# A change to a kernel

A Trainium2 kernel in raw Bass. Each change is traced through the code before it is run; then its result is given, and at the end why.

## The inputs

From the reference program:

~~~python
kernel_name = 'mk_xattn_seq_d4_seqx_r4_3a11d9'
~~~

The reference program's inputs, by name, type and shape:

~~~text
x: float32 [8, 112, 512]
ctx_1024: float32 [8, 375, 256]
pos_1xS: int32 [1, 112]
mask_BxS_ik0: int32 [8, 112]
mask_BxS2_bk0: bool [8, 375]
L0_xattn_ln_in_w: float32 [512]
L0_xattn_ln_post_attn_w: float32 [512]
L0_xattn_ln_post_cross_w: float32 [512]
L0_xattn_v_qkv: float32 [512, 1536]
L0_xattn_l_qkv: float32 [512, 1536]
L0_xattn_v_dense: float32 [512, 512]
L0_xattn_l_dense: float32 [512, 512]
L0_xattn_cq_w: float32 [512, 256]
L0_xattn_ckv_w: float32 [256, 512]
L0_xattn_cdense_w: float32 [256, 512]
L0_xattn_v_gate: float32 [512, 1376]
L0_xattn_v_up: float32 [512, 1376]
L0_xattn_v_down: float32 [1376, 512]
L0_xattn_l_gate: float32 [512, 1376]
L0_xattn_l_up: float32 [512, 1376]
L0_xattn_l_down: float32 [1376, 512]
L1_xattn_ln_q_g: float32 [512]
L1_xattn_ln_q_b: float32 [512]
L1_xattn_Wq: float32 [512, 1024]
L1_xattn_Wkv: float32 [256, 2048]
L1_xattn_Wo: float32 [1024, 512]
L1_xattn_attn_gate: float32 [1]
L1_xattn_ln_ff_g: float32 [512]
L1_xattn_ln_ff_b: float32 [512]
L1_xattn_W1: float32 [512, 2048]
L1_xattn_W2: float32 [2048, 512]
L1_xattn_ff_gate: float32 [1]
L2_xattn_W_mem: float32 [512, 256]
L2_xattn_W_gate: float32 [512, 1024]
L2_xattn_b_gate: float32 [512]
L2_xattn_norm_w: float32 [512]
L3_xattn_ln_q_g: float32 [512]
L3_xattn_ln_q_b: float32 [512]
L3_xattn_Wq: float32 [512, 1024]
L3_xattn_Wkv: float32 [256, 2048]
L3_xattn_Wo: float32 [1024, 512]
L3_xattn_attn_gate: float32 [1]
L3_xattn_ln_ff_g: float32 [512]
L3_xattn_ln_ff_b: float32 [512]
L3_xattn_W1: float32 [512, 2048]
L3_xattn_W2: float32 [2048, 512]
L3_xattn_ff_gate: float32 [1]
~~~

## The kernel

This version passes the check below. Parts that the changes do not touch are left out, as marked.

~~~python
from contextlib import ExitStack
import concourse.bass as bass
from concourse import mybir
F32 = mybir.dt.float32
F32R = mybir.dt.float32r
U8 = mybir.dt.uint8
I32 = mybir.dt.int32
ALU = mybir.AluOpType
ACT = mybir.ActivationFunctionType
AX_X = mybir.AxisListType.X
P = 128
SCRATCH = 1024
B, S, D = 8, 112, 512
T = B * S
HALF = T // 2
BPH = B // 2
KD = D // P
S2, CC, KEYS = 375, 256, 125
KC = CC // P
CH = S2 // KEYS
NH = 16
ITILES = 11
INNER = 1024
FF = 2048
BLOCKS = 8
SLOT = BLOCKS * P
RAW_RING = 3
RING = 4
BIG = 3.4028234663852886e38
LAG = 2
NPROB = 6
NMASK = 4
NTURN = 5
POOL = 3
STORED = [("qk", 8), ("v", 4), ("dense", 4), ("kv0", 1), ("cq", 1), ("cdense", 1), ("gu", 22), ("down", 11),
          ("kv1", 4), ("Wq1", 4), ("Wo1", 4), ("kv3", 4), ("ff1", 16), ("mem", 1), ("memT", 1), ("gate", 4),
          ("Wq3", 4), ("Wo3", 4), ("ff3", 16)]
STORED0 = {}
N_STORED = 0
for _name, _n in STORED:
    STORED0[_name] = N_STORED
    N_STORED += _n
PLAIN = {"mem", "memT", "gate"}
ETILES = 2 * ITILES
def mlp_chunks():
    out = []
    for i in range(ETILES):
        out.append(("gu", i))
        if i % 2:
            out.append(("down", i // 2))
    return out
def uses(name):
    n = dict(STORED)[name]
    if name == "gu":
        return [(half, m, c) for half in range(2) for m, c in mlp_chunks()]
    if name in ("ff1", "ff3", "gate"):
        return [(half, name, c) for half in range(2) for c in range(n)]
    return [(0, name, c) for c in range(n)]
def batches(kind, *bs):
    return [(0, kind, b) for b in bs]
def per_batch(L):
    out = []
    for b in range(2, B):
        out += [(0, f"q{L}", 2 * b - 2), (0, f"ctx{L}", b), (0, f"q{L}", 2 * b - 1)]
    return out + batches(f"q{L}", 2 * B - 2, 2 * B - 1)
def with_kv1(chunks):
    out = list(chunks)
    for c, u in enumerate(uses("kv1")):
        out.insert(out.index((1, "gu", 4 + 4 * c)), u)
    return out
WORK = (uses("qk") + uses("v") + batches("ctx0", 0, 1) + uses("dense") + uses("kv0") + uses("cq") + batches("mcross", 0, 1) +
        [u for b in range(2, B) for u in ((0, "ctx0", b), (0, "mcross", b))] + uses("cdense") + with_kv1(uses("gu")) +
        batches("ctx1", 0, 1) + uses("Wq1") + batches("q1", 0, 1) + uses("Wo1") + per_batch(1) + uses("kv3") +
        uses("ff1") + uses("mem") + uses("memT") + uses("gate") +
        batches("ctx3", 0, 1) + uses("Wq3") + batches("q3", 0, 1) + uses("Wo3") + per_batch(3) + uses("ff3"))
MASKINGS = ("mcross",)
USES = [u for u in WORK if u[1] not in ("q1", "q3") + MASKINGS]
USES_OF = {name: uses(name) for name in ("kv0", "kv1", "kv3")}
USE_NO = {u: n for n, u in enumerate(USES)}
SPLITS = [u for u in WORK if u[1] not in PLAIN and u[1] not in MASKINGS]
SPLIT_NO = {u: n for n, u in enumerate(SPLITS)}
RING_USES = [u for u in SPLITS if u[1][:2] not in ("kv", "ct", "q1", "q3")]
RING_NO = {u: n for n, u in enumerate(RING_USES)}
VECS = ["L0_xattn_ln_in_w", "L0_xattn_ln_post_cross_w", "L0_xattn_ln_post_attn_w",
        "L1_xattn_ln_q_g", "L1_xattn_ln_q_b", "L1_xattn_ln_ff_g", "L1_xattn_ln_ff_b",
        "L2_xattn_norm_w", "L2_xattn_b_gate",
        "L3_xattn_ln_q_g", "L3_xattn_ln_q_b", "L3_xattn_ln_ff_g", "L3_xattn_ln_ff_b"]
C_ID, C_MEAN, C_ROT, C_COS, C_SIN, C_CAUSAL, C_POS, C_EVEN, C_ODD, C_H4, C_H8, C_END = (
    0, 128, 256, 384, 512, 640, 752, 753, 754, 755, 759, 767)
NORMS = [("rms", "L0_xattn_ln_in_w", None, 1e-6), ("rms", "L0_xattn_ln_post_cross_w", None, 1e-6),
         ("rms", "L0_xattn_ln_post_attn_w", None, 1e-6),
         ("ln", "L1_xattn_ln_q_g", "L1_xattn_ln_q_b", 1e-5), ("ln", "L1_xattn_ln_ff_g", "L1_xattn_ln_ff_b", 1e-5),
         ("rms", "L2_xattn_norm_w", None, 1e-6),
         ("ln", "L3_xattn_ln_q_g", "L3_xattn_ln_q_b", 1e-5), ("ln", "L3_xattn_ln_ff_g", "L3_xattn_ln_ff_b", 1e-5)]
S_PART = {"s": range(KD), "s0": range(2), "s1": range(2, KD)}
LATE = (1, 2)
X_PART = {"x": range(KD), "x0": range(1), "x1": range(1, 2), "x2": range(2, 3), "x3": range(3, KD)}
class PoolPlan:
    def __init__(self):
        self.n = 0
        self.count = {"act": 0, "dve": 0}
        self.tiles = {}
        self.order = []
        self.bank = []
        self.banks = list(range(POOL))
        self.last = {}
    def use(self, banks):
        self.banks = list(banks)
    def add(self, key, who):
        self.count[who] += 1
        self.bank.append(self.banks[0])
        self.banks = self.banks[1:] + self.banks[:1]
        self.tiles[key] = (self.n, who, self.count[who])
        self.order.append((who, self.count[who]))
        self.n += 1
        return self.n - 1
class Attention:
    def __init__(self, name, nh, nk, group, outgroup, mask, k_heads, v_heads, sem):
        self.name, self.nh, self.nk, self.group, self.outgroup, self.mask = name, nh, nk, group, outgroup, mask
        self.chunks = 1 if nk <= P else CH
        self.kw = nk // self.chunks
        self.steps = B * nh
        self.k_heads, self.v_heads = k_heads, v_heads
        self.k_slots = 3 if mask == "keys" else 2
# ... lines 125 to 140 left out
def build(nc, xT, ctxF, ctxK, kmask, tt, ttT, pos, walls, vecs, gates, consts, outT):
    ctx = ExitStack()
    with ctx:
        place = [SCRATCH + 128]
        def at(name, shape, dt, offset):
            return nc.alloc_sbuf_tensor_at(name, shape, dt, offset=offset)
        def sb(name, shape, dt=F32):
            size = 1 if dt == U8 else 4
            for d in shape[1:]:
                size *= d
            offset = place[0]
            place[0] += -(-size // 32) * 32
            return at(name, shape, dt, offset)
        def sem(name):
            return ctx.enter_context(nc.semaphore(name))
# ... lines 156 to 210 left out
        kk2 = sb("kk2", [P, 2, 376], F32R)
        cst = sb("cst", [P, C_END])
        vec = sb("vec", [P, len(VECS), KD])
        cosT = sb("cosT", [P, S])
# ... lines 215 to 240 left out
        psum = ctx.enter_context(nc.psum_tensor("psum", [P, 8, 512], F32))
        def pool_bank(n):
            return psum[:, plan.bank[n], :]
        def s_bank(a, s):
            return psum[0:S, (3, 4, 1, 2)[s % a.s_banks], :]
        def t_bank(g):
            return psum[:, 5 + g % 2, :]
        pv_bank = psum[:, 7, :]
        ident = cst[:, C_ID:C_ID + P]
        mean_w = cst[:, C_MEAN:C_MEAN + P]
        rot_w = cst[:, C_ROT:C_ROT + P]
        causal = cst[0:S, C_CAUSAL:C_CAUSAL + S]
        raw_in = [sem(f"raw_in{i}") for i in range(RAW_RING)]
        split_h = sem("split_h")
# ... lines 255 to 282 left out
        chain = sem("chain")
# ... lines 284 to 293 left out
        centred = sem("centred")
        att_self = Attention("self", NH, S, 4, 4, "causal", 0, 0, sem)
        att_c0 = Attention("cross0", NH, S2, 1, 8, None, 8, 16, sem)
        att_1 = Attention("cross1", NH, S2, 1, 4, "keys", 2, 4, sem)
        att_2 = Attention("memory", 1, S2, 1, 1, None, 0, 0, sem)
        att_3 = Attention("cross3", NH, S2, 1, 4, "keys", 2, 4, sem)
        ATT = {"0": att_c0, "1": att_1, "3": att_3}
# ... lines 301 to 308 left out
        def norm_done(eng, nn, half, k=KD - 1):
            eng.wait_ge(normed, turn_of[nn, half] * KD + k + 1)
        def tile_done(eng, key):
            _, who, count = plan.tiles[key]
            eng.wait_ge(emptied[who], count)
        def hcols(half):
            return slice(half * HALF, (half + 1) * HALF)
        def bcols(b):
            return slice(b * S, (b + 1) * S)
        def by_half(ms, mpc, hooks):
            seq = []
            for half in range(2):
                for m in range(ms):
                    seq.append(("tile", half, m, m // mpc))
                    seq += hooks.get((half, m), [])
            return seq
        def qk_order(hooks):
            seq = []
            for group in range(2):
                for half in range(2):
                    for m in range(4 * group, 4 * group + 4):
                        seq.append(("tile", half, m, m))
                        seq += hooks.get((group, half, m), [])
            return seq
        def spread(nn, half, first):
            at_ = dict(s0=3, s1=4, v=5, r=6, f0=7, f1=8, f2=9, f3=10, f4=11)
            if NORMS[nn][0] == "ln":
                at_.update(a=1, m=2)
            at_ = dict(sorted(at_.items(), key=lambda e: e[1]))
            return parts(nn, half, **{p: (first, m) for p, m in at_.items()})
        def parts(nn, half, **at_):
            out = {}
            for p, key in at_.items():
                out.setdefault(key, []).append(("norm", nn, half, p))
            return out
        def both(*hooks):
            out = {}
            for h in hooks:
                for key, v in h.items():
                    out[key] = out.get(key, []) + v
            return out
        SEQ = {
            "qk": [("norm", 0, 0, "s"), ("norm", 0, 0, "v"), ("table",), ("norm", 0, 0, "f")] + qk_order(parts(0, 1, s=(0, 0, 0), v=(0, 0, 1), f=(0, 0, 1))),
            "dense": by_half(4, 1, parts(1, 0, x=(0, 3), v=(1, 1), f=(1, 2))),
            "cq": [("norm", 1, 1, "x")] + by_half(2, 2, parts(1, 1, v=(0, 1), f=(0, 1))),
# ... lines 354 to 373 left out
        MLPS = ["mlp", "ff1", "ff3"]
        HIDDEN = {"mlp": ETILES, "ff1": 16, "ff3": 16}
        hid0 = {"mlp": 0, "ff1": 2 * ETILES, "ff3": 2 * ETILES + 32}
        def hid_no(name, half, m):
            return hid0[name] + half * HIDDEN[name] + m
        def mlp_out(name, half):
            return (MLPS.index(name) * 2 + half) * KD
        X_OF_NORM = {1: "dense", 2: "cdense", 3: "mlp", 4: "Wo1", 7: "Wo3"}
        def x_ready(eng, nn, half, k):
# ... lines 383 to 394 left out
        def x_whole(eng, nn, half):
            if nn == 0:
                x_ready(eng, nn, half, 0)
            else:
                x_ready(eng, nn, half, KD - 1)
        def norm_src(nn):
            return fused if nn == 5 else x
        RAW = [("qk",) + it[1:3] for it in SEQ["qk"] if it[0] == "tile"]
        def projected(a, s):
            if not a.k_heads:
                return []
            first = {att_c0: -4}.get(a, 1)
            second = {att_c0: -1}.get(a, 2)
            if s == -1:
                return [("K", i, 0) for i in range(a.k_slots - 1)] + ([("V", 0, 0), ("V", 0, 1)] if second < 0 else [])
            out = []
            if s % a.k_heads == 0:
                out.append(("K", s // a.k_heads + a.k_slots - 1, 0))
            for part, shift in enumerate((first, second)):
                if (s - shift) % a.v_heads == 0:
                    out.append(("V", (s - shift) // a.v_heads, part))
            return [u for u in out if u[1] < a.steps // (a.k_heads if u[0] == "K" else a.v_heads)]
        def keys_of(a, i):
            return kk[:, i % a.k_slots] if i % a.k_slots < 2 else kk2
        def head_of(a, s):
            h = s % a.nh
            return h // 8 * 8 + (0, 2, 4, 6, 1, 3, 5, 7)[h % 8] if a is att_c0 else h
        block = ctx.enter_context(nc.Block())
        @block.tensor
        def _(pe):
            def begin_tile(key, who):
                n = plan.add(key, who)
                bank_free(plan.bank[n])
                plan.last[plan.bank[n]] = n
                return n
            def bank_free(bank):
                if bank in plan.last:
                    w, count = plan.order[plan.last[bank]]
                    pe.wait_ge(emptied[w], count)
            def product(out, pairs):
                for i, (lhsT, rhs) in enumerate(pairs):
                    last = nc.tensor.matmul(out, lhsT, rhs, start=(i == 0), stop=(i == len(pairs) - 1))
                return last
            def product3(out, quads):
                n = len(quads)
                for i, (ah, al, bh, bl) in enumerate(quads):
                    nc.tensor.matmul(out, ah, bh, start=(i == 0), stop=False)
                    nc.tensor.matmul(out, ah, bl, start=False, stop=False)
                    last = nc.tensor.matmul(out, al, bh, start=False, stop=(i == n - 1))
                return last
            def product3_early(out, quads, nn, half):
                n = len(quads)
                for i, (ah, al, bh, bl) in enumerate(quads):
                    pe.wait_ge(nhigh, split_turn[nn, half] * KD + i + 1)
                    nc.tensor.matmul(out, ah, bh, start=(i == 0), stop=False)
                    nc.tensor.matmul(out, al, bh, start=False, stop=False)
                for i, (ah, al, bh, bl) in enumerate(quads):
                    norm_done(pe, nn, half, i)
                    last = nc.tensor.matmul(out, ah, bl, start=False, stop=(i == n - 1))
                return last
            def chunk(name, c, use=0):
                u = (use, name, c)
                if name in PLAIN:
                    n = USE_NO[u]
                    pe.wait_ge(raw_in[n % RAW_RING], 16 * (n // RAW_RING + 1))
                    return raw[:, n % RAW_RING, :]
                n = RING_NO[u]
                pe.wait_ge(split_l, SPLIT_NO[u] + 1)
                return wh[:, n % RING, :], wl[:, n % RING, :]
            def norm_part(nn, half, part):
                kind = NORMS[nn][0]
                if part == "m":
                    n = begin_tile(("mean", nn, half), "dve")
                    pe.wait_ge(summed_up, sum_no[nn, half, "m"])
                    nc.tensor.matmul(pool_bank(n)[:, 0:HALF], mean_w, total[:, :], start=True, stop=True)\
                        .then_inc(tile_ready, 1)
                elif part == "v":
                    n = begin_tile(("var", nn, half), "act")
                    pe.wait_ge(summed_up, sum_no[nn, half, "v"])
                    nc.tensor.matmul(pool_bank(n)[:, 0:HALF], mean_w, total[:, :], start=True, stop=True)\
                        .then_inc(tile_ready, 1)
            qk_seen = [0]
            def tables():
                pe.wait_ge(onehot_done, 1)
                for i, c in enumerate((C_COS, C_SIN)):
                    n = begin_tile(("table", i), "act")
                    nc.tensor.matmul(pool_bank(n)[:, 0:S], cst[0:S, c:c + P], onehot[:, :],
                                     start=True, stop=True).then_inc(tile_ready, 1)
            def stage(name, rhs_of, nblocks, who, mpc, ready=None, nn=None, items=None, only=None):
                seq = SEQ[name]
                first_of = {}
                for j, it in enumerate(seq):
                    if it[0] == "tile":
                        first_of.setdefault(it[1], j)
                key = (lambda it: (it[1], it[3])) if name == "gate" else (lambda it: (0, it[3]))
                last_use = {key(it): j for j, it in enumerate(seq) if it[0] == "tile"}
                for j in items or range(len(seq)):
                    it = seq[j]
                    if it[0] == "norm":
                        norm_part(*it[1:])
                        continue
                    if it[0] == "table":
                        tables()
                        continue
                    _, half, m, c = it
                    use, _c = key(it)
                    w = chunk(name, c, use)
                    first = first_of[half] == j
                    if ready and (first or name in PLAIN):
                        ready(half, m)
                    for e in range(len(who)) if only is None else [only]:
                        n = begin_tile((name, half, m, e) if len(who) > 1 else (name, half, m), who[e])
                        out = pool_bank(n)[:, 0:HALF]
                        base = ((m % mpc) * len(who) + e) * nblocks
                        blk = [slice((base + i) * P, (base + i + 1) * P) for i in range(nblocks)]
                        if name in PLAIN:
                            last = product(out, [(w[:, blk[i]], rhs_of(half, i)) for i in range(nblocks)])
                        else:
                            quads = [(w[0][:, blk[i]], w[1][:, blk[i]], *rhs_of(half, i)) for i in range(nblocks)]
                            if nn is not None and first and e == 0:
                                last = product3_early(out, quads, nn, half)
                            else:
                                last = product3(out, quads)
                        last.then_inc(tile_ready, 1)
                    if name == "qk":
                        if qk_seen[0] >= 1:
                            rotate(qk_seen[0] - 1)
                        qk_seen[0] += 1
                    if last_use[key(it)] == j and only in (None, len(who) - 1):
                        chunk_last[(use, name, c)] = (tile_ready, plan.n)
            def mlp(name, nn):
                nt = HIDDEN[name]
                def down(half, i):
                    g = hid_no(name, half, i)
                    if name == "mlp":
                        u = (half, "down", i // 2)
                        base = (i % 2) * KD
                        done_with = i % 2 == 1
                    else:
                        u = (half, name, i)
                        base = KD
                        done_with = True
                    w = chunk(u[1], u[2], u[0])
                    if i == 0 and mlp_out(name, half):
# ... lines 539 to 541 left out
                    for m in range(KD):
                        blk = slice((base + m) * P, (base + m + 1) * P)
                        out = psum[:, 4 + m, 0:HALF]
                        nc.tensor.matmul(out, w[0][:, blk], ah, start=(i == 0), stop=False)
                        nc.tensor.matmul(out, w[0][:, blk], al, start=False, stop=False)
                        last = nc.tensor.matmul(out, w[1][:, blk], ah, start=False, stop=(i == nt - 1))
                    last.then_inc(acc_step, 1)
                    if done_with:
                        chunk_last[u] = (acc_step, g + 1)
                items = SEQ[name]
                for j, it in enumerate(items):
# ... lines 553 to 555 left out
                    _, half, m, _c = it
                    w = chunk("gu" if name == "mlp" else name, m, half)
                    src = [(nh_[:, k, hcols(half)], nl_[:, k, hcols(half)]) for k in range(KD)]
                    for e in range(2 if name == "mlp" else 1):
# ... lines 560 to 567 left out
                    if name == "mlp":
                        chunk_last[(half, "gu", m)] = (tile_ready, plan.n)
                    if m >= 1:
                        down(half, m - 1)
                    if m == nt - 1:
                        down(half, m)
            def project(a, kind, i, part):
# ... lines 575 to 577 left out
                L = a.name[-1]
# ... lines 579 to 597 left out
            def scores(a, s):
                b, h = s // a.nh, s % a.nh
                if h == 0:
                    if a is att_self:
                        pe.wait_ge(rope_done, 16)
                    elif a is att_2:
                        pe.wait_ge(ctx2_in[b % 2], 16 * (b // 2 + 1))
                        tile_done(pe, ("mem", 1, 1))
                    elif a is att_c0:
                        pe.wait_ge(laid_out, b + 1)
                if a.mask == "keys" and s % 8 == 0:
                    pe.wait_ge(split_l, SPLIT_NO[0, "q" + a.name[-1], s // 8] + 1)
                if a.k_heads and s % a.k_heads == 0:
                    tile_done(pe, (a.name, "K", s // a.k_heads, 0))
                if a is att_2:
                    if s >= 2:
                        pe.wait_ge(a.exped, s - 1)
                    product(s_bank(a, s)[:, 0:a.nk], [(hw[:, k, bcols(b)], ctxb[:, b % 2, k, 0:S2]) for k in range(KC)])\
                        .then_inc(a.scored, 1)
                    return
                if s >= a.s_banks:
                    if a is att_c0:
                        pe.wait_ge(a.exped, s - a.s_banks + 2)
                    else:
                        pe.wait_ge(a.maxed, s)
                elif a is att_c0:
                    for bank in (3, 4) if s == 0 else (1, 2, 5, 6, 7):
                        bank_free(bank)
                wide = a.nk + a.nk % 2
                passes = [(0, 0), (0, 1), (1, 0)] if a.k_heads else [(0, 0)]
                for n, (i, j) in enumerate(passes):
                    for t in (s, s + 1):
                        h = head_of(a, t)
                        if a is att_self:
                            rows = slice(32 * (h % 4), 32 * (h % 4) + 32)
                            q, k = qT[rows, h // 4, bcols(b)], kT[rows, h // 4, bcols(b)]
                        elif a is att_c0:
                            rows = slice(32 * (h % 8 // 2), 32 * (h % 8 // 2) + 32)
                            q, k = qmx[rows, b % 2, i, h // 8, h % 2, :], keys_of(a, s // 8)[rows, j, :]
                        else:
                            rows = slice(64 * (h % 2), 64 * (h % 2) + 64)
                            q, k = (qd, ql)[i][rows, s // 8 % 2, h // 2 % 4, :], keys_of(a, s // 2)[rows, j, :]
                        last = nc.tensor.matmul(s_bank(a, t)[:, 0:wide], q, k, start=(n == 0), stop=(n == len(passes) - 1))
                        if n == len(passes) - 1:
                            last.then_inc(a.scored, 1)
            def turn(a, s):
                g = s // a.group
                pe.wait_ge(a.exped if a is att_c0 else a.scaled, s + 1)
                if g >= 2 and s % a.group == 0:
                    pe.wait_ge(a.probs_out, g - 1)
                for c in range(a.chunks):
                    o = (s % a.group + c) * S
                    last = nc.tensor.transpose(t_bank(g)[0:a.kw, o:o + S],
                                               probs[s % NPROB][:, c * a.kw:(c + 1) * a.kw], ident[0:S, 0:S])
                last.then_inc(a.turned, 1)
            def weigh(a, u):
                s0 = u * a.quad
                b, h0 = s0 // a.nh, s0 % a.nh
                p = s0 // a.outgroup
                pe.wait_ge(a.probs_out, (u + 1) * a.quad // a.group)
                if a is att_self and h0 == 0:
                    tile_done(pe, ("vproj", b, 1))
                if a.v_heads and s0 % a.v_heads == 0:
                    tile_done(pe, (a.name, "V", s0 // a.v_heads, 1))
                if s0 % a.outgroup == 0 and p >= 1:
                    pe.wait_ge(a.out, p)
                if a is att_c0:
                    pe.wait_ge(a.recip, u + 1)
                    nc.tensor.transpose(pv_bank[:, (2 + u % 2) * S:(3 + u % 2) * S],
                                        rexp[:, u % 2].rearrange("p h n -> p (h n)"), ident[0:S, 0:S])
                if a is att_2:
                    pe.wait_ge(ctxt_in[b % 4], 16 * (b // 4 + 1))
                    pT = probsT[s0 % NTURN]
                    for e in range(KC):
                        last = product(pv_bank[:, e * S:(e + 1) * S],
                                       [(ctxt[0:KEYS, b % 4, c * CC + e * P:c * CC + (e + 1) * P], pT[0:KEYS, c * S:(c + 1) * S])
                                        for c in range(CH)])
                    last.then_inc(a.summed, 1)
                    return
                if a is att_self:
                    pT = probsT[u % NTURN]
                    for j in range(4):
                        h = h0 + j
                        last = nc.tensor.matmul(pv_bank[32 * j:32 * j + 32, 0:S], vS[:, b, 32 * h:32 * h + 32],
                                                pT[0:S, j * S:(j + 1) * S], start=True, stop=True)
                    last.then_inc(a.summed, 1)
                    return
                for pair in ((0, 1, 2, 3),) if a is att_c0 else ((0, 1), (2, 3)):
                    for c in range(CH):
                        for i in pair:
                            h = head_of(a, s0 + i)
                            pT = probsT[(s0 + i) % NTURN][0:KEYS, c * S:(c + 1) * S]
                            if a is att_c0:
                                o, w, ov, col = 32 * (h // 2 % 4), 32, 32 * (h // 2), h % 2
                            else:
                                o, w, ov, col = 64 * (h % 2), 64, 64 * (h % 4), h // 2 % 2
                            slot = s0 // a.v_heads % 2
                            last = nc.tensor.matmul(pv_bank[o:o + w, col * S:(col + 1) * S],
                                                    v1[0:KEYS, slot, c, ov:ov + w], pT,
                                                    start=(c == 0), stop=(c == CH - 1))
                last.then_inc(a.summed, 1)
            def values(b, e, k):
                if k == 0:
                    begin_tile(("vproj", b, e), ("act", "dve")[e])
                n = plan.n - 1
                h_, l_ = chunk("v", 2 * e + k // 2)
                cols = slice((k % 2) * D, (k % 2) * D + D)
                out = pool_bank(n)[0:S, :]
                high, low = nh_[:, k, bcols(b)], nl_[:, k, bcols(b)]
                nc.tensor.matmul(out, high, h_[:, cols], start=(k == 0), stop=False)
                nc.tensor.matmul(out, high, l_[:, cols], start=False, stop=False)
                last = nc.tensor.matmul(out, low, h_[:, cols], start=False, stop=(k == KD - 1))
                if k == KD - 1:
                    last.then_inc(tile_ready, 1)
                    if b == B - 1:
                        for c in (2 * e, 2 * e + 1):
                            chunk_last[(0, "v", c)] = (tile_ready, plan.n)
            def attention(a):
                pairs, wide = a.steps // a.pair, a.quad // a.pair
                for n in range(pairs + LAG + 2):
                    heads = range(a.pair * n, a.pair * n + a.pair)
                    if n < pairs:
                        scores(a, heads[0])
                        for s in heads:
                            for unit in projected(a, s):
                                project(a, *unit)
                            if a is att_self and s % 2 == 0 and s // NH + 1 < B:
                                values(s // NH + 1, s % NH // 8, s % 8 // 2)
                        if a is att_self and n >= pairs - 8:
                            i = n - (pairs - 8)
                            dense(items=[i // 2], only=i % 2)
                    if 0 <= n - LAG < pairs:
                        for s in heads:
                            turn(a, s - LAG * a.pair)
                    w = n - LAG - 1
                    if 0 <= w < pairs and w % wide == wide - 1:
                        weigh(a, w // wide)
            pe.wait_ge(cst_in, 16)
            def nhl(half, i):
                return nh_[:, i, hcols(half)], nl_[:, i, hcols(half)]
            def rotate(i):
                pe.wait_ge(raw_qk, i + 1)
                n = begin_tile(("rot", i), "dve")
                nc.tensor.matmul(pool_bank(n)[:, 0:HALF], rot_w, scr[:, i % 2, :],
                                 start=True, stop=True).then_inc(tile_ready, 1)
            def dense(items, only=None):
                stage("dense", nhl, KD, ("dve", "dve"), 1, items=items, only=only,
                      ready=lambda half, m: pe.wait_ge(att_self.out, att_self.steps // 8 * (half + 1)))
            stage("qk", nhl, KD, ("dve", "dve"), 1, nn=0)
            rotate(len(RAW) - 1)
            for e in range(2):
                for k in range(KD):
                    values(0, e, k)
            attention(att_self)
            pe.wait_ge(att_self.out, att_self.steps // 4)
            plan.use(range(8))
            dense(items=range(4, len(SEQ["dense"])))
            for unit in projected(att_c0, -1):
                project(att_c0, *unit)
            stage("cq", nhl, KD, ("dve",), 2, nn=1)
            plan.use([0])
            attention(att_c0)
            pe.wait_ge(att_c0.exped, att_c0.steps)
            plan.use(range(POOL + 1))
            stage("cdense", nhl, KC, ("dve",), 4, ready=lambda half, m: pe.wait_ge(att_c0.out, att_c0.steps // 16 * (half + 1)))
            mlp("mlp", 2)
            plan.use(range(POOL))
            bank_free(POOL)
            for L, a, nq, nf in ((1, att_1, 3, 4), (3, att_3, 6, 7)):
                for unit in projected(a, -1):
                    project(a, *unit)
                stage(f"Wq{L}", nhl, KD, ("act",), 2, nn=nq)
                attention(a)
                stage(f"Wo{L}", lambda half, i: (oh8[:, i, hcols(half)], ol8[:, i, hcols(half)]), 8, ("dve",), 1,
                      ready=lambda half, m, a=a: pe.wait_ge(a.out, a.steps // a.outgroup // 2 * (half + 1)))
                mlp(f"ff{L}", nf)
                if L == 1:
                    stage("mem", lambda half, i: x[:, i, hcols(half)], KD, ("act",), 2,
                          ready=lambda half, m: pe.wait_ge(acc_used, mlp_out("ff1", half) + KD))
                    attention(att_2)
                    stage("memT", lambda half, i: pc[:, i, hcols(half)], KC, ("act",), 4,
                          ready=lambda half, m: pe.wait_ge(att_2.out, B))
# ... lines 780 to 782 left out
        def _(act):
            given = [0]
            def empty(key):
                n, who, count = plan.tiles[key]
                given[0] += 1
                assert who == "act" and count == given[0]
                act.wait_ge(tile_ready, n + 1)
                return pool_bank(n)
            def norm_part(nn, half, part):
                kind, wname, bname, e = NORMS[nn]
                if part in X_PART:
                    x_whole(act, nn, half)
                    act.wait_ge(vec_in, 16)
                    for k in X_PART[part]:
                        i = turn_of[nn, half] * KD + k
                        nc.scalar.activation(nh_[:, k, hcols(half)], x[:, k, hcols(half)], ACT.Copy,
                                             scale=vec[:, VECS.index(wname), k:k + 1]).then_inc(nhigh, 1)
                        if i >= 2:
                            act.wait_ge(sq_used, i - 1)
# ... lines 802 to 821 left out
                elif part[0] == "f" and nn != 5 and nn not in LATE:
                    for k in range(KD) if part == "f" else [int(part[1])]:
# ... lines 824 to 826 left out
                        if kind == "ln":
                            ins = nc.scalar.activation(nh_[:, k, hcols(half)], xc[:, k, :], ACT.Identity,
                                                       bias=vec[:, VECS.index(bname), k:k + 1])
                        else:
                            ins = nc.scalar.copy(nh_[:, k, hcols(half)], xc[:, k, :])
                        ins.then_inc(nhigh, 1)
            def stage(name, each):
                for it in SEQ[name]:
                    if it[0] == "norm":
                        norm_part(*it[1:])
                    elif it[0] == "table":
                        for i, dst in enumerate((cosT, sinT)):
                            bank = empty(("table", i))
                            nc.scalar.copy(dst[:, :], bank[:, 0:S]).then_inc(emptied["act"], 1)
                    elif each:
                        each(it[1], it[2])
            def context(a, b):
                if a is att_2:
                    act.dma_start(ctxb[:, b % 2, :, 0:S2], ctxF[b]).then_inc(ctx2_in[b % 2], 16)
                elif a.mask == "keys":
                    if b >= 2:
                        act.wait_ge(a.masked, b - 1)
                    act.dma_start(mask8[:, b % 2, :], kmask[b].partition_broadcast(S)).then_inc(a.mask_in[b % 2], 16)
# ... lines 850 to 878 left out
            def attention(a):
                pairs = a.steps // a.pair
                for n in range(pairs + LAG):
                    heads = range(a.pair * n, a.pair * n + a.pair)
                    if n < pairs and a is not att_c0:
                        exponents(a, heads)
                    for s in heads if n < pairs else ():
                        for unit in projected(a, s):
                            project(a, *unit)
                        if a is att_self and s % 8 == 7 and s // NH + 1 < B:
                            values(s // NH + 1, s % NH // 8)
                        if a.mask == "keys" and s % NH == NH - 1 and s // NH + 2 < B:
                            context(a, s // NH + 2)
                        if a is att_2 and s + 2 < B:
                            context(a, s + 2)
                    for t in range(heads[0] - LAG * a.pair, heads[0] - LAG * a.pair + a.pair):
                        if t < 0 or t % a.group < a.group - 1:
                            continue
# ... lines 897 to 902 left out
                        if a is att_2 and 3 <= g < B - 1:
                            act.wait_ge(a.summed, g - 2)
                            key_major(g + 1)
                    if n < pairs and a is att_c0:
                        exponents(a, heads)
            def key_major(b):
                act.dma_start(ctxt[0:KEYS, b % 4, :], ctxK[b]).then_inc(ctxt_in[b % 4], 16)
# ... lines 910 to 913 left out
            act.wait_ge(eps_done, 2)
            stage("qk", None)
            act.wait_ge(gate_in_s, 16)
            nc.scalar.activation(gate_t[:, :], gate_in[:, :], ACT.Tanh).then_inc(gate_done, 1)
            act.wait_ge(vmT_done, 2)
            act.wait_ge(rope_done, 16)
            def values(b, e):
                if e:
                    return
                bank = empty(("vproj", b, 0))
                if b >= 2:
                    tile_done(act, ("vproj", b - 2, 1))
                nc.scalar.activation(vtmp[:, b % 2, :], bank[0:S, :], ACT.Copy,
                                     scale=vmT[:, 0, b:b + 1]).then_inc(emptied["act"], 1)
            values(0, 0)
            attention(att_self)
            act.wait_ge(att_self.summed, att_self.steps // att_self.quad)
            stage("dense", None)
            for unit in projected(att_c0, -1):
                project(att_c0, *unit)
            def cq(half, m):
                tile_done(act, ("cq", half, m))
                nc.scalar.copy(qch[:, m, hcols(half)], xc[:, half * KC + m, :]).then_inc(q_high, 1)
# ... lines 937 to 943 left out
                def high(g, src):
                    if name == "mlp":
                        act.wait_ge(hid_done, g + 1)
                    if g >= 2:
                        act.wait_ge(acc_step, g - 1)
                    nc.scalar.copy(hid_h[:, g % 2, :], src).then_inc(hid_high, 1)
# ... lines 950 to 967 left out
            for L, a in ((1, att_1), (3, att_3)):
                for unit in projected(a, -1):
                    project(a, *unit)
                def wq(half, m, L=L):
                    bank = empty((f"Wq{L}", half, m))
                    nc.scalar.mul(q1[:, m, hcols(half)], bank[:, 0:HALF], -0.125).then_inc(emptied["act"], 1)
                stage(f"Wq{L}", wq)
                attention(a)
                if L == 1:
                    for b in range(2):
                        context(att_2, b)
                    act.wait_ge(att_1.summed, att_1.steps // att_1.quad)
                    for b in range(4):
                        key_major(b)
                stage(f"Wo{L}", None)
                stage(f"ff{L}", hidden(f"ff{L}"))
                if L == 1:
                    def memp(half, m):
                        bank = empty(("mem", half, m))
                        nc.scalar.mul(hw[:, m, hcols(half)], bank[:, 0:HALF], -float(D) ** -0.5).then_inc(emptied["act"], 1)
# ... lines 988 to 992 left out
                    def memt(half, m):
                        bank = empty(("memT", half, m))
                        nc.scalar.copy(mc[:, m, hcols(half)], bank[:, 0:HALF]).then_inc(emptied["act"], 1)
                    stage("memT", memt)
                    def fgate(half, m):
                        i = half * KD + m
                        bank = empty(("gate", half, m))
                        if i >= 2:
                            act.wait_ge(fused_done, i - 1)
                        nc.scalar.activation(scr[:, i % 2, :], bank[:, 0:HALF], ACT.Sigmoid,
                                             bias=vec[:, VECS.index("L2_xattn_b_gate"), m:m + 1])\
                            .then_inc(emptied["act"], 1)
                    stage("gate", fgate)
        @block.vector
        def _(dve):
            given = [0]
            links = [0]
            def link(ins):
                links[0] += 1
                ins.then_inc(chain, 1)
                return links[0]
            def empty(key):
                n, who, count = plan.tiles[key]
                given[0] += 1
                assert who == "dve" and count == given[0]
                dve.wait_ge(tile_ready, n + 1)
                return pool_bank(n)
            def sum_free(nn, half, what):
                j = sum_no[nn, half, what] - 2
                if j >= 0:
                    dve.wait_ge(tile_ready, plan.tiles[sums[j]][0] + 1)
# ... lines 1024 to 1117 left out
            def stage(name, each, items=None):
                for j in items or range(len(SEQ[name])):
                    it = SEQ[name][j]
                    if it[0] == "norm":
                        norm_part(*it[1:])
                    elif each and it[0] == "tile":
                        each(it[1], it[2])
            def residual(name, gate=None):
                def each(half, m):
                    bank = empty((name, half, m))
                    xs = x[:, m, hcols(half)]
                    if gate is None:
                        ins = nc.vector.tensor_add(xs, bank[:, 0:HALF], xs)
                    else:
                        ins = nc.vector.scalar_tensor_tensor(xs, bank[:, 0:HALF], gate_t[:, gate:gate + 1], xs,
                                                             ALU.mult, ALU.add)
                    ins.then_inc(emptied["dve"], 1)
                return each
            def out_group(a, p):
                dve.wait_ge(a.summed, (p + 1) * a.outgroup // a.quad)
                s = p * a.outgroup
                b, h = s // a.nh, s % a.nh
# ... lines 1140 to 1162 left out
            def project(a, kind, i, part):
                if kind == "V":
                    return
                bank = empty((a.name, kind, i, part))
                dve.wait_ge(a.k_high, i + 1)
                own = keys_of(a, i)
                last = nc.vector.tensor_sub(own[:, 1, :], bank[:, 0:376], own[:, 0, :].bitcast(F32))
                last.then_inc(emptied["dve"], 1)
            def values(b, e):
                if not e:
                    return
                bank = empty(("vproj", b, 1))
                tile_done(dve, ("vproj", b, 0))
                nc.vector.scalar_tensor_tensor(vS[:, b, :], bank[0:S, :], vmT[:, 1, b:b + 1], vtmp[:, b % 2, :],
                                               ALU.mult, ALU.add).then_inc(emptied["dve"], 1)
# ... lines 1178 to 1197 left out
            def quad_sums(a, u):
                dve.wait_ge(a.exped, 4 * u + 4)
                if u >= 2:
                    dve.wait_ge(a.summed, u - 1)
                own, j = slice(4 * (u % 2), 4 * (u % 2) + 4), u % 2
                nc.vector.reciprocal(rexp[:, j, :, 16 * j:16 * j + 16],
                                     rsum8[:, own].unsqueeze(2).broadcast_to([S, 4, 16])).then_inc(a.recip, 1)
# ... lines 1205 to 1274 left out
            def part_of(name, half, m, e, scale, out):
                bank = empty((name, half, m, e))
                mine = (vm, vml)[e][:, half * BPH:(half + 1) * BPH, :].rearrange("p b s -> p (b s)")
                n = link(nc.vector.scalar_tensor_tensor(out, bank[:, 0:HALF], scale, mine, ALU.mult, ALU.mult))
                dve.wait_ge(chain, n)
                dve.sem_inc(emptied["dve"], 1)
# ... lines 1281 to 1299 left out
            done = [0]
            def qk(half, m):
                i = done[0]
                done[0] += 1
                out = scr[:, i % 2, :]
                t = scr[:, 2 + m % 2, :]
                for e, dst in enumerate((out, t)):
                    part_of("qk", half, m, e, -float(32) ** -0.5 if m < KD else 1.0, dst)
                nc.vector.tensor_add(out, out, t).then_inc(raw_qk, 1)
                dve.wait_ge(raw_qk, i + 1)
                if i >= 1:
                    rope(i - 1)
            def dense(half, m, parts=(0, 1)):
                xs = x[:, m, hcols(half)]
                for e in parts:
                    t = scr[:, 2 * (m % 2) + e, :]
                    part_of("dense", half, m, e, 1.0, t)
                    ins = nc.vector.tensor_add(xs, xs, t)
                    if e == 0:
                        dve.wait_ge(chain, link(ins))
                    else:
                        ins.then_inc(dense_done, 1)
# ... lines 1322 to 1328 left out
            def cq(half, m):
                bank = empty(("cq", half, m))
                nc.vector.scalar_tensor_tensor(xc[:, half * KC + m, :], bank[:, 0:HALF], -0.25, rstd[:, :],
                                               ALU.mult, ALU.mult).then_inc(emptied["dve"], 1)
                if m < KC - 1:
                    return
                for j in range(KC):
                    i = half * KC + j
                    dve.wait_ge(q_high, i + 1)
                    nc.vector.tensor_sub(qcl[:, j, hcols(half)], xc[:, i, :], qch[:, j, hcols(half)].bitcast(F32))\
                        .then_inc(q_low, 1)
# ... lines 1340 to 1344 left out
                def low(g, src):
                    dve.wait_ge(hid_high, g + 1)
                    nc.vector.tensor_sub(hid_l[:, g % 2, :], src, hid_h[:, g % 2, :].bitcast(F32)).then_inc(hid_low, 1)
# ... lines 1348 to 1393 left out
                    def fuse(half, m):
                        i = half * KD + m
                        cols = hcols(half)
                        tile_done(dve, ("gate", half, m))
                        t = scr[:, 2 + i % 2, :]
                        dve.wait_ge(chain, link(nc.vector.tensor_mul(t, scr[:, i % 2, :], mc[:, m, cols])))
                        nc.vector.tensor_add(fused[:, m, cols], t, x[:, m, cols]).then_inc(fused_done, 1)
                    stage("gate", fuse)
        @block.gpsimd
        def _(pool):
            def projected_all(a, b):
                return 1 + max(plan.tiles[a.name, "K", (b + 1) * NH // a.k_heads - 1, 0][0],
                               plan.tiles[a.name, "V", (b + 1) * NH // a.v_heads - 1, 1][0])
            def slot(u):
# ... lines 1408 to 1421 left out
                if name == "kv0":
                    pool.wait_ge(att_self.scored, att_self.steps)
                    return chunk_raw, kv0h[:, :], kv0l[:, :]
                if name[:2] == "kv":
                    if name == "kv1":
                        pool.wait_ge(att_c0.scored, att_c0.steps)
                    else:
                        pool.wait_ge(tile_ready, projected_all(att_1, B - 1))
# ... lines 1430 to 1450 left out
            def lay_out(u):
                _, name, b = u
                pool.wait_ge(q_low, (b // BPH + 1) * KC)
                if b >= 2:
                    pool.wait_ge(att_c0.scored, NH * (b - 1))
                work = [(qmx[:, b % 2, i, :, j, :], t[:, :, bcols(b)].bitcast(F32), (C_EVEN, C_ODD)[j])
                        for j in range(2) for i, t in enumerate((qch, qcl))]
                for dst, src, col in work:
                    last = nc.gpsimd.tensor_scalar(dst, src, cst[:, col:col + 1], None, ALU.mult)
                last.then_inc(laid_out, 1)
# ... lines 1461 to 1482 left out
        def _(sp):
            sp.dma_start(scr[0:S, 3, 0:S].bitcast(I32), pos.partition_broadcast(S)).then_inc(pos_in, 16)
            sp.dma_start(cst[:, :], consts).then_inc(cst_in, 16)
            sp.dma_start(vself[:, 0:T].bitcast(I32), tt.partition_broadcast(P)).then_inc(tt_in, 16)
            sp.dma_start(scr[0:S, 2, 2 * B:4 * B].bitcast(I32), ttT).then_inc(ttT_in, 16)
# ... lines 1488 to 1503 left out
def kernel(**inputs):
# ... lines 1505 to 1507 left out
    def get(name):
        return np.asarray(inputs[name])
    def blocks(w, m):
        k_tiles = -(-w.shape[0] // P)
        out = np.zeros((k_tiles, P, P), w.dtype)
        part = w[:, m * P:(m + 1) * P]
        for k in range(k_tiles):
            rows = part[k * P:(k + 1) * P]
            out[k, :rows.shape[0], :rows.shape[1]] = rows
        return list(out)
    def v(name):
        return get(name)
    walls = np.zeros((N_STORED, P, SLOT), np.float32)
    def put(name, c, blist):
        for i, blk in enumerate(blist):
            walls[STORED0[name] + c][:, i * P:(i + 1) * P] = blk
    def put_tiles(name, ms, mpc, weights):
        for m in range(ms):
            if m % mpc == 0:
                acc = []
            for w in weights:
                acc += blocks(w, m)
            if m % mpc == mpc - 1 or m == ms - 1:
                put(name, m // mpc, acc)
    def out_blocks(w, k):
        out = np.zeros((P, D), w.dtype)
        rows = w[k * P:(k + 1) * P]
        out[:rows.shape[0]] = rows
        return [out[:, m * P:(m + 1) * P] for m in range(KD)]
    vq, lq = v("L0_xattn_v_qkv"), v("L0_xattn_l_qkv")
    put_tiles("qk", 8, 1, [vq, lq])
# ... lines 1539 to 1561 left out
    def rows_first(w):
        k = w.shape[0] // P
        return np.ascontiguousarray(w.reshape(k, P, w.shape[1]).transpose(1, 0, 2).reshape(P, -1))
# ... lines 1565 to 1578 left out
    emb = np.tile(freqs, (1, P // 16))
# ... lines 1580 to 1592 left out
    after = np.concatenate([types[1:], np.zeros_like(types[:1])])
# ... lines 1594 to 1608 left out
    args = [nc.dram_tensor(f"in_{n}", a.shape, mybir.dt.from_np(a.dtype), kind="ExternalInput").ap()
            for n, a in arrays.items()]
    out = nc.dram_tensor("outT", [P, KD, T], F32, kind="ExternalOutput").ap()
# ... lines 1612 to 1616 left out
~~~

## The check

Each version is built for the chip and then run in the instruction-level simulator with its race detector on. The run must end, and the outputs must be finite and agree with the reference within bounds. A version can fail by a data race, a semaphore race, a deadlock, NaN or inf, wrong values, a read of memory that it has not written, or a refusal by the build. The simulator fills memory that was never written with NaN and refuses most reads of bytes that still belong to an earlier tile.

## Change 1, to the kernel above

~~~diff
--- before.py
+++ after.py
@@ -63,10 +63,11 @@
     for b in range(2, B):
         out += [(0, f"q{L}", 2 * b - 2), (0, f"ctx{L}", b), (0, f"q{L}", 2 * b - 1)]
     return out + batches(f"q{L}", 2 * B - 2, 2 * B - 1)
+KV1_AT = [(0, "gu", 7), (0, "gu", 16), (1, "gu", 3), (1, "gu", 12)]
 def with_kv1(chunks):
     out = list(chunks)
     for c, u in enumerate(uses("kv1")):
-        out.insert(out.index((1, "gu", 4 + 4 * c)), u)
+        out.insert(out.index(KV1_AT[c]), u)
     return out
 WORK = (uses("qk") + uses("v") + batches("ctx0", 0, 1) + uses("dense") + uses("kv0") + uses("cq") + batches("mcross", 0, 1) +
         [u for b in range(2, B) for u in ((0, "ctx0", b), (0, "mcross", b))] + uses("cdense") + with_kv1(uses("gu")) +
@@ -473,6 +474,9 @@
                     pe.wait_ge(summed_up, sum_no[nn, half, "v"])
                     nc.tensor.matmul(pool_bank(n)[:, 0:HALF], mean_w, total[:, :], start=True, stop=True)\
                         .then_inc(tile_ready, 1)
+            def keep_warm(n):
+                for _ in range(n):
+                    nc.tensor.matmul(psum[:, 7, 0:HALF], mean_w, cst[:, 0:HALF], start=True, stop=True)
             qk_seen = [0]
             def tables():
                 pe.wait_ge(onehot_done, 1)
@@ -500,6 +504,8 @@
                     use, _c = key(it)
                     w = chunk(name, c, use)
                     first = first_of[half] == j
+                    if name == "qk" and first:
+                        keep_warm(6)
                     if ready and (first or name in PLAIN):
                         ready(half, m)
                     for e in range(len(who)) if only is None else [only]:
@@ -716,6 +722,11 @@
                 pairs, wide = a.steps // a.pair, a.quad // a.pair
                 for n in range(pairs + LAG + 2):
                     heads = range(a.pair * n, a.pair * n + a.pair)
+                    if a is att_c0 and n == 2:
+                        keep_warm(3)
+                    if a is att_self and n > pairs:
+                        pe.wait_ge(a.out, a.steps // a.outgroup - (pairs + LAG + 2 - n))
+                        keep_warm(1)
                     if n < pairs:
                         scores(a, heads[0])
                         for s in heads:
@@ -743,6 +754,7 @@
             def dense(items, only=None):
                 stage("dense", nhl, KD, ("dve", "dve"), 1, items=items, only=only,
                       ready=lambda half, m: pe.wait_ge(att_self.out, att_self.steps // 8 * (half + 1)))
+            keep_warm(10)
             stage("qk", nhl, KD, ("dve", "dve"), 1, nn=0)
             rotate(len(RAW) - 1)
             for e in range(2):
~~~

### Trace

**Step 1, the hunks in order.**
- Hunk 1: `KV1_AT` moves the four `kv1` uses in `WORK` from before `(1, "gu", 4/8/12/16)` to before `(0, "gu", 7)`, `(0, "gu", 16)`, `(1, "gu", 3)`, `(1, "gu", 12)`. This touches the raw ring order, the use and split numbers, and the Pool split order.
- Hunk 2: new `keep_warm(n)`, n fp32 matmuls into `psum[:, 7, 0:HALF]`, with HALF = 896 // 2 = 448. No semaphore is incremented.
- Hunk 3: `keep_warm(6)` at the first `qk` tile of each half.
- Hunk 4: in `attention`, `keep_warm(3)` for `att_c0` at n == 2. For `att_self` at n > pairs there is a wait on `a.out` and `keep_warm(1)`.
- Hunk 5: `keep_warm(10)` before the `qk` stage.

**Step 2, hunk 1.** `ETILES` is 22, so `gu` 7 and 16 of half 0, and 3 and 12 of half 1, are all in `uses("gu")`, and `out.index` finds each one. The order of the four `kv1` uses stays c = 0, 1, 2, 3. `USE_NO`, `SPLIT_NO` and `RING_NO` are all derived from `WORK`, so producers and consumers renumber together. `RING_USES` excludes names starting with `kv`, so the wh/wl ring order does not change. Pool reaches the first `kv1` earlier and meets `pool.wait_ge(att_c0.scored, att_c0.steps)`. Every score of `att_c0` is issued before `cdense` and `mlp`, neither of which is needed to meet that wait, so no cycle appears. The `kv1` destination and any bytes it shares with others stand in left-out lines, so this place stays open on that point only.

**Step 3, operands of `keep_warm`.** The stationary operand is `mean_w`, `cst[:, 128:256]`, and the moving one is `cst[:, 0:448]`. `C_END` is 767, so both are within bounds. Both are F32 over 128 partitions. The output is 448 fp32 = 1792 bytes, inside the 2 KiB bank that the Trainium skill's PSUM page gives as the limit for one matmul. Is `cst` loaded first? `sp.dma_start(cst[:, :], consts)` writes all of it, and `pe.wait_ge(cst_in, 16)` precedes every call. The operands are legal.

**Step 4, hunks 5 and 3.** Who else uses bank 7 before self attention? The plan starts with `self.banks = list(range(POOL))`, banks 0, 1, 2, and `qk`, `rot`, `table`, `values` and norm tiles all draw from those. `pv_bank` is first written by `weigh` in `attention(att_self)`. `keep_warm(10)` and the two calls of 6 therefore meet no reader. The first `weigh` writes with `start=True` on the same engine, whose matmuls complete in program order, so no stale sum is carried over. `begin_tile` is not called, so `plan.n` and the `tile_ready` counts stay right. These hunks close.

**Step 5, `att_c0` at n == 2.** `cq` and the first projections ran under `plan.use(range(8))`, so a pool tile may have stood in bank 7. Is it evacuated? `scores` takes two heads per call, so n = 0 and 1 give s = 0 and 2. With `s_bank` listing four banks, s = 2 reaches `elif a is att_c0` and runs `bank_free` over (1, 2, 5, 6, 7), which includes bank 7. Afterwards `plan.use([0])` keeps new tiles away. The first `weigh` needs w % 2 == 1, so w = 1 and n = 4. At n = 2 bank 7 holds nothing that is still to be read. `bank_free(7)` closes this one, with `s_banks` itself in a left-out line.

**Step 6, `att_self` tail.** steps = 8 * 16 = 128. `scores` covers `for t in (s, s + 1)`, so a pair is 2 and pairs = 64. `weigh` covers `for j in range(4)`, so quad is 4 and wide = 2. outgroup is 4, hence 32 output groups, which `pe.wait_ge(att_self.out, att_self.steps // 4)` confirms as the total.

The last trips, with w = n - 3 and u = w // 2 when w is odd:
- n = 62: w = 59, `weigh(29)`.
- n = 64: w = 61, `weigh(30)`. Its own wait is `pe.wait_ge(a.out, p)` with p = 30.
- n = 65: new wait for 32 - (64 + 4 - 65) = 29, then `keep_warm(1)`; w = 62, no weigh.
- n = 66: new wait for 30, `keep_warm(1)`, then `weigh(31)`, which waits for out >= 31.
- n = 67: new wait for 31, then `keep_warm(1)`; no weigh.

**Step 7, does the wait protect the tile in the bank?** At n = 65, bank 7 holds the product of u = 30, written in columns 0:S = 0:112 of all four 32-partition strips. Its evacuation is output group 30, whose completion takes `a.out` to 31. The new wait asks only for 29, which `weigh(30)` already exceeded with its wait for 30. So the wait is met at once and the matmul into columns 0:448 of bank 7 follows `weigh(30)` directly.

The reader is `out_group`, which begins with `dve.wait_ge(a.summed, (p + 1) * a.outgroup // a.quad)`, that is 31 for p = 30. This increment comes from the last matmul of `weigh(30)`, before the new matmul. Its read lines are left out, but `a.summed` is the only release printed for it and `a.out` is what `weigh` itself uses before reusing the bank.

Does anything else on the PE queue stand between? At n = 65 the `turn` calls come after `keep_warm`, and `scores` does not run because n >= pairs. Nothing orders the read of group 30 against this write.

**Step 8, the other two trips.** At n = 66 the wait for 30 is again already met, while group 30 may still be unread; only the later `weigh(31)` asks for 31. At n = 67 bank 7 holds u = 31, and 31 was already reached inside `weigh(31)`, while 32 would mark its evacuation. Each trip is short of the count that marks the bank as free. The later wait for 32 comes after the loop, too late.

**Step 9, consequence.** The PSUM page states that a TensorE write and another engine's access to one bank and quadrant at once is a collision, and that software must order them. The write also replaces columns 0:112 with `mean_w` products, so a late reader would take wrong data. The race detector sees a PE write and a read of bank 7 with no order between them on any schedule, and this precedes any output comparison.

**Step 10, weighing.** The calls before `qk`, inside it and in `att_c0` close. The `kv1` move has only unseen lines against it and comes later. The unordered write to bank 7 at n = 65 of self attention is met first, with the same fault at n = 66 and 67. The forecast is a data race on PSUM bank 7; wrong attention values would be the second face of the same fault.

Verdict before the run: it fails with a data race (chance of passing: 4 in 100).

### Result

The version failed with a data race.

~~~text
PsumBankConflict: PSUM bank conflict (core 0): DVE READ(psum) and the earlier PE WRITE(psum) both use PSUM bank 7, partitions 0-31, and nothing orders them: the earlier instruction is PE instruction #1096 and engine DVE is only synchronized with PE instructions through #1092.
Prior Instruction I-1712 :  PE Matmult wait:S[self_out]>=30 out=[dt.float32@psum_set+3584:[[4096, 128], [1, 448]]] in=[dt.float32@cst_95_set:[[767, 128], [1, 448]], dt.float32@cst_95_set+128:[[767, 128], [1, 128]]] start_tensor_calc=True stop_tensor_calc=True tile_size=(128, 128) tile_position=(0, 0) 
Current Instruction I-20784 : DVE TensorCopy wait:S[self_summed]>=31 out=[dt.float32r@nh_57_set+2576:[[3584, 128], [1, 112]]] in=[dt.float32@psum_set+3584:[[4096, 128], [1, 112]]]  update:S[chain]++1
~~~

## Trying a fix

Steps 7 and 8 found it. PE #1096, waiting `S[self_out]>=30`, is the n = 66 warm matmul; DVE, after `self_summed>=31`, is ordered through #1092, the end of `weigh(30)`. Bank 7 needs 31, 31, 32 before the three warm matmuls, after the last `turn` calls.

~~~diff
--- before.py
+++ after.py
@@ -725,7 +725,4 @@
                     if a is att_c0 and n == 2:
                         keep_warm(3)
-                    if a is att_self and n > pairs:
-                        pe.wait_ge(a.out, a.steps // a.outgroup - (pairs + LAG + 2 - n))
-                        keep_warm(1)
                     if n < pairs:
                         scores(a, heads[0])
@@ -742,4 +739,7 @@
                             turn(a, s - LAG * a.pair)
                     w = n - LAG - 1
+                    if a is att_self and n > pairs:
+                        pe.wait_ge(a.out, w // wide)
+                        keep_warm(1)
                     if 0 <= w < pairs and w % wide == wide - 1:
                         weigh(a, w // wide)
~~~

With w = 62, 63 and 64 the waits ask for 31, 31 and 32, every group already weighed. No PE work separates the first from `weigh(31)`'s own wait for 31, and the last repeats the wait after the loop, so no new cycle appears. What remains is the risk that the `kv1` move collides with a left-out destination or reader, a fault that this race would have hidden. Chance of passing: 88 in 100.

The patched version passed the check.

The run confirms that the waits 31, 31 and 32 order the three warm matmuls behind the reads of bank 7, and that the `kv1` move passes beside them; the patched version was not run on a chip. The patch cures the fault, but gives up any warm matmul while the last group is still being copied. Moving the block below `turn` was not tested alone. The forecast's "No PE work separates the first from `weigh(31)`'s own wait" is inexact: two warm matmuls do, and neither signals anything.

## Why change 1 failed

The rule is that a matmul may overwrite a product in PSUM only once it is ordered after the other engine's read of it, here by a count that marks the product as read. It comes from the Trainium skill's PSUM page, where two engines on one bank and quadrant need ordering, even at different columns.

Before the change, `pe.wait_ge(a.out, p)` in `weigh` and the wait for all 32 groups after the loop protected bank 7.

A chip could be harmed too: an overlap would raise a collision error and spoil the read, and a late DVE would copy overwritten data (not run).

The trace in hindsight. The forecast of the trace was right. Steps 6 to 8 decided it, with the count needed on each trip set against the count asked for.

One step was inexact, 10: "at n = 65 of self attention is met first". The message names the wait for 30, which is n = 66; the n = 65 write is open to the same race but was not the pair reported.

Step 7 rested on the left-out reading lines of `out_group`; the result settles that doubt, showing a read of bank 7 released by `self_summed`. That `a.out` rises only after this read, on which the patch rests, also stands in left-out lines; the passing run bears it out. The left-out `kv1` destination in step 2 and the `s_banks` of step 5 get no answer from the failure, though the patched version keeps both places and passes.

To carry over. When filler matmuls are added to a PSUM bank that another engine evacuates, compare the wait's number on each trip with the count that marks the last product as read, since a wait that an earlier instruction on that engine already met adds no order to what was there.
